# A change to a kernel

A Trainium2 kernel in Tile for eight cores. Each change is traced through the code before it is run; then its result is given, and at the end why.

## The inputs

From the reference program:

~~~python
kernel_name = 'mk_adj_resnorm_d2_adj_r2_eb3365'
~~~

The reference program's inputs, by name, type and shape, before any split over the cores:

~~~text
x: bfloat16 [3072, 128]
adj: bfloat16 [3072, 3072]
L0_gnn_w_h: bfloat16 [384, 128]
L0_gnn_w_hf: bfloat16 [256, 128]
L0_gnn_wq: bfloat16 [2, 128, 128]
L0_gnn_wk: bfloat16 [2, 128, 128]
L0_gnn_wv: bfloat16 [2, 128, 128]
L0_gnn_ffn_w: bfloat16 [2, 128, 128]
L0_gnn_ffn_b: bfloat16 [2, 128]
L1_gnn_W0: bfloat16 [3, 128, 128]
L1_gnn_b0: bfloat16 [128]
L1_gnn_W1: bfloat16 [3, 128, 128]
L1_gnn_b1: bfloat16 [128]
~~~

## The kernel

This version passes the check below.

~~~python
import concourse.bass as bass
from concourse import mybir
from concourse.masks import make_identity
BF = mybir.dt.bfloat16
F32 = mybir.dt.float32
ACT = mybir.ActivationFunctionType
ALU = mybir.AluOpType
R, T, P = 8, 3, 128
GROUPS = [list(range(8))]
ORDER = [(0, 0), (0, 1), (1, 0), (1, 1), (0, 2), (1, 2), (2, 0), (2, 1), (2, 2)]
ORDERED = {mybir.EngineType.PE, mybir.EngineType.Activation, mybir.EngineType.DVE, mybir.EngineType.Pool}
def input_shard_spec():
    return {"adj": (("core_a", "core_b", "hbm"), None)}
def kernel(tc, ins, outs):
    nc = tc.nc
    out = outs[0]
    with (
        tc.sbuf_pool(name="const", bufs=1) as cp,
        tc.sbuf_pool(name="work", bufs=2) as wp,
        tc.psum_pool(name="psum", bufs=2) as pp,
        tc.tile_pool(name="dram", bufs=1, space=bass.MemoryType.DRAM) as dp,
    ):
        Body(tc, nc, ins, out, cp, wp, pp, dp).run()
class Body:
    def __init__(self, tc, nc, ins, out, cp, wp, pp, dp):
        self.tc, self.nc, self.ins, self.out = tc, nc, ins, out
        self.cp, self.wp, self.pp, self.dp = cp, wp, pp, dp
    def c(self, shape, dt, name):
        return self.cp.tile(shape, dt, name=name, tag=name)
    def w(self, shape, dt, name, bufs=2):
        return self.wp.tile(shape, dt, name=name, tag=name, bufs=bufs)
    def bank(self, k, shape, dt, name):
        self.nps = getattr(self, "nps", 0) + 1
        return self.pp.tile(shape, dt, name=f"{name}_{self.nps}", tag=f"ps{self.nps}", bufs=1, offset=2048 * k)
    def big(self, shape, dt, name):
        self.kb = (getattr(self, "kb", -1) + 1) % len(self.slots)
        return self.bank(2 * self.slots[self.kb], shape, dt, name)
    def rot(self, shape, dt, name):
        self.kr = (getattr(self, "kr", -1) + 1) % len(self.rots)
        return self.bank(self.rots[self.kr], shape, dt, name)
    def att_ps(self, shape, dt, name):
        return self.bank(6, shape, dt, name)
    def misc(self, shape, dt, name="misc"):
        self.kmm = (getattr(self, "kmm", -1) + 1) % len(self.miscs)
        return self.bank(self.miscs[self.kmm], shape, dt, name)
    def m1(self, shape, dt, name):
        if self.late:
            self.km = 13 - getattr(self, "km", 6)
            return self.bank(self.km, shape, dt, name)
        return self.misc(shape, dt, name)
    def warm(self, n, rhs, lhs=None):
        ps = self.att_ps([P, 512], F32, "warm")
        for _ in range(n):
            self.nc.tensor.matmul(ps[:, :rhs.shape[-1]], rhs[:, :P] if lhs is None else lhs, rhs, start=True, stop=True)
    def load(self):
        nc, ins = self.nc, self.ins
        self.A = [self.c([P, 3072], BF, f"A{c}") for c in range(T)]
        adj = ins["adj"][:, :].rearrange("(p t) j -> p t j", t=T)
        self.xall = self.c([P, R, T, P], BF, "xall")
        x = ins["x"][:, :].rearrange("(r p t) f -> p r (t f)", r=R, t=T)
        xv = self.xall[:].rearrange("p r t f -> p r (t f)")
        sy, ac = nc.sync, nc.scalar
        for h, q in enumerate((sy, ac)):
            q.dma_start(out=xv[:, h * 4:(h + 1) * 4], in_=x[:, h * 4:(h + 1) * 4])
        self.wh = self.c([P, 3, P], BF, "wh")
        ac.dma_start(out=self.wh[:], in_=ins["L0_gnn_w_h"][:, :].rearrange("(i p) f -> p i f", p=P))
        self.whf = self.c([P, 2, P], BF, "whf")
        ac.dma_start(out=self.whf[:], in_=ins["L0_gnn_w_hf"][:, :].rearrange("(i p) f -> p i f", p=P))
        for h in range(2):
            sy.dma_start(out=self.A[0][:, h * 1536:(h + 1) * 1536], in_=adj[:, 0, h * 1536:(h + 1) * 1536])
        self.nat = {}
        sy.dma_start(out=self.A[1][:], in_=adj[:, 1, :])
        for n in ("wk", "wv", "wq", "ffn_w"):
            self.nat[n] = self.c([P, 2, P], BF, "nat_" + n)
            if n == "ffn_w":
                sy.dma_start(out=self.A[2][:], in_=adj[:, 2, :])
            sy.dma_start(out=self.nat[n][:], in_=ins["L0_gnn_" + n][:, :, :].rearrange("b o f -> o b f"))
        self.fb = self.c([1, 2, P], BF, "fb")
        sy.dma_start(out=self.fb[:], in_=ins["L0_gnn_ffn_b"][:, :].rearrange("(o b) f -> o b f", o=1))
        self.W = {}
        for l in range(2):
            self.W[l] = self.c([P, 3, P], BF, f"W{l}")
            sy.dma_start(out=self.W[l][:], in_=ins[f"L1_gnn_W{l}"][:, :, :].rearrange("k f o -> f k o"))
        self.bb = self.c([1, P], BF, "bb")
        sy.dma_start(out=self.bb[:], in_=ins["L1_gnn_b0"][:].rearrange("(o f) -> o f", o=1))
        sy.dma_start(out=self.b1[0:1, :], in_=ins["L1_gnn_b1"][:].rearrange("(o f) -> o f", o=1))
    def consts(self):
        nc = self.nc
        self.idb = self.c([P, P], BF, "idb")
        self.idf = self.c([P, P], F32, "idf")
        make_identity(nc, self.idb[:])
        make_identity(nc, self.idf[:])
        self.wz = self.c([P, P], BF, "wz")
        nc.vector.memset(self.wz[:], 0.5)
        self.mhalf = self.c([P, 1], F32, "mhalf")
        nc.vector.memset(self.mhalf[:], -0.5)
        self.mone = self.c([P, 1], F32, "mone")
        nc.vector.memset(self.mone[:], -1.0)
        self.xe = self.c([P, P + 1], F32, "xe")
        nc.vector.memset(self.xe[:, P:], (1e-6 * P) ** 0.5)
        self.ones = self.c([2, P], BF, "ones")
        nc.vector.memset(self.ones[:], 1.0)
        iot = self.c([P, 24], mybir.dt.int32, "iot")
        nc.gpsimd.iota(iot[:], pattern=[[1, 24]], base=0, channel_multiplier=0)
        self.iota = self.c([P, 24], F32, "iota")
        nc.gpsimd.tensor_copy(self.iota[:], iot[:])
        self.st = [self.c([P, 9], F32, f"st{i}") for i in range(2 * T)]
        for st in self.st:
            nc.gpsimd.memset(st[:, 6:8], 0.0)
            nc.gpsimd.memset(st[:, 8:9], 1e-5 * P)
        warm = self.c([P, 1], F32, "warmt")
        nc.scalar.activation(warm[:], self.mhalf[:], ACT.Tanh)
        self.warm(26, self.wz[:])
        pid = nc.scalar.partition_id()
        self.xl = self.c([P, T * P], BF, "xl")
        nc.scalar.copy(
            self.xl[:], self.xall[:].rearrange("p r t f -> p r (t f)")[:, bass.ds(pid, 1), :].rearrange("p o f -> p (o f)")
        )
    def setup(self):
        nc = self.nc
        V, S, PE = nc.vector, nc.scalar, nc.tensor
        G = self.att_ps([P, 512], F32, "G")
        for i in range(24):
            s = self.xall[:, i // 3, i % 3, :]
            PE.matmul(G[:, :P], s, s, start=(i == 0), stop=(i == 23))
        Gf = self.c([P, P], F32, "Gf")
        V.tensor_copy(Gf[:], G[:, :P])
        ps = self.rot([P, 3, P], BF, "xlps")
        for c in range(T):
            PE.transpose(ps[:, c, :], self.xl[:, c * P:(c + 1) * P], self.idb[:])
        xlT = self.c([P, 3, P], BF, "xlT")
        xlTf = self.c([P, 3, P], F32, "xlTf")
        S.copy(xlTf[:], ps[:])
        self.adj_quarter(0, 0)
        self.adj_quarter(0, 1)
        gx = self.rot([P, T * P], F32, "Gx")
        for c in range(T):
            PE.matmul(gx[:, c * P:(c + 1) * P], xlTf[:, c, :], Gf[:], start=True, stop=True)
        cn2 = self.c([P, T], F32, "cn2")
        rcn = self.c([P, T], F32, "rcn")
        for c in range(T):
            junk = self.w([P, P], F32, "junk")
            V.tensor_tensor_reduce(junk[:], gx[:, c * P:(c + 1) * P], self.xl[:, c * P:(c + 1) * P], 1.0, 0.0, ALU.mult, ALU.add, cn2[:, c:c + 1])
        nc.gpsimd.tensor_tensor(rcn[:], cn2[:], self.mhalf[:].to_broadcast([P, T]), ALU.pow)
        S.copy(xlT[:], ps[:])
        self.adj_quarter(0, 2)
        self.adj_quarter(0, 3)
        wps = self.rot([P, 4, P], BF, "wtps")
        for i, src in enumerate((self.whf[:, 0, :], self.whf[:, 1, :], self.wh[:, 1, :], self.wh[:, 2, :])):
            PE.transpose(wps[:, i, :], src, self.idb[:])
        wt = self.c([P, 4, P], BF, "wt")
        V.tensor_copy(wt[:], wps[:])
        self.xlT, self.wt = xlT, wt
        self.gxs = self.c([P, T, P], F32, "gxs")
        for c in range(T):
            S.mul(self.gxs[:, c, :], gx[:, c * P:(c + 1) * P], rcn[:, c:c + 1])
    def attw(self, b):
        nc, V = self.nc, self.nc.vector
        ps = self.rot([P, 3, P], BF, f"wt_{b}")
        for i, n in enumerate(("wk", "wv", "wq")):
            nc.tensor.transpose(ps[:, i, :], self.nat[n][:, b, :], self.idb[:])
        wqd = self.c([P, 2, 2, 64], BF, f"wqd{b}")
        wkd = self.c([P, 2, 2, 64], BF, f"wkd{b}")
        wv = self.c([P, P], BF, f"wv{b}")
        hd = [ps[:, i, :].rearrange("p (h d) -> p h d", h=2) for i in (0, 2)]
        for d in range(2):
            V.tensor_copy(wkd[:, :, d, :], hd[0])
        V.tensor_copy(wv[:], ps[:, 1, :])
        for d in range(2):
            V.tensor_copy(wqd[:, :, d, :], hd[1])
        self.wqd.append(wqd)
        self.wkd.append(wkd)
        self.wv.append(wv)
    def ffw(self):
        ps = self.rot([P, 2, P], BF, "ffps")
        for b in range(2):
            self.nc.tensor.transpose(ps[:, b, :], self.nat["ffn_w"][:, b, :], self.idb[:])
        ff = self.c([P, 2, P], F32, "ff")
        self.nc.vector.tensor_copy(ff[:], ps[:])
        self.ffT = [ff[:, b, :] for b in range(2)]
        yield
        ps = self.rot([P, 2], F32, "bbps")
        self.nc.tensor.matmul(ps[:, 0:1], self.bb[:], self.ones[0:1, 0:1], start=True, stop=True)
        self.nc.tensor.matmul(ps[:, 1:2], self.fb[:, 0, :], self.ones[0:1, 0:1], start=True, stop=True)
        self.b0T = self.c([P, 1], F32, "b0T")
        self.nc.vector.tensor_copy(self.b0T[:], ps[:, 0:1])
        self.nfb = self.c([P, 1], F32, "nfb")
        self.nc.vector.tensor_scalar(self.nfb[:], ps[:, 1:2], -1.0, None, ALU.mult)
        yield
        ps = self.rot([P, P], F32, "fbps")
        self.nc.tensor.matmul(ps[:], self.ones[0:1, :], self.fb[:, 1, :], start=True, stop=True)
        self.fbb = self.c([P, P], F32, "fbb")
        self.nfbb = self.c([P, P], F32, "nfbb")
        self.nc.vector.tensor_copy(self.fbb[:], ps[:])
        self.nc.vector.tensor_scalar(self.nfbb[:], ps[:], -1.0, None, ALU.mult)
        yield
        ctr = self.c([P, P], BF, "ctr")
        self.nc.gpsimd.tensor_scalar(ctr[:], self.idb[:], -1.0 / P, None, ALU.add)
        ps = self.rot([P, P], F32, "W2cps")
        self.nc.tensor.matmul(ps[:], ctr[:], self.W2x[0][:], start=True, stop=True)
        self.W2c = self.c([P, P], BF, "W2c")
        self.nc.vector.tensor_copy(self.W2c[:], ps[:])
        yield
    def adj_quarter(self, c, u):
        nc = self.nc
        A = self.A[c][:].rearrange("q (r p t) -> q r t p", r=R, t=T)
        if u == 0:
            self.adjT.append(self.c([P, R, T, P], BF, f"adjT{c}"))
        ps = self.rot([P, 2 * T, P], BF, "adjps")
        for i in range(2):
            for t in range(T):
                nc.tensor.transpose(ps[:, i * T + t, :], A[:, u * 2 + i, t, :], self.idb[:])
        dst = self.adjT[c][:, u * 2:u * 2 + 2, :, :].rearrange("p r t n -> p (r t) n")
        (nc.vector.tensor_copy if u % 2 and (c, u) != (2, 3) else nc.scalar.copy)(dst, ps[:])
    def y_part(self, c, hook=None):
        nc, PE = self.nc, self.nc.tensor
        Y = self.rot([P, P], F32, "Yps")
        for i in range(24):
            if i == 12 and hook:
                hook()
            if c == 0 and i == 12:
                Wps = self.rot([P, 2 * P], F32, "Wps")
                PE.matmul(Wps[:], self.wh[:, 0, :], self.wt[:, 0:2, :].rearrange("p a b -> p (a b)"), start=True, stop=True)
                self.Wf = self.c([P, 2 * P], F32, "Wf")
                nc.vector.tensor_copy(self.Wf[:], Wps[:])
            PE.matmul(Y[:], self.xall[:, i // T, i % T, :], self.adjT[c][:, i // T, i % T, :], start=(i == 0), stop=False)
        PE.matmul(Y[:], self.gxs[:, c, :], self.idf[:], start=False, stop=True)
        Yf = self.w([P, P], F32, "Yf")
        nc.vector.tensor_copy(Yf[:], Y[:])
        self.Yf[c] = Yf
    def f_part(self, c):
        nc, PE, V = self.nc, self.nc.tensor, self.nc.vector
        f0 = self.rot([P, P], F32, "f0")[:]
        PE.matmul(f0, self.wt[:, 2, :], self.xlT[:, c, :], start=True, stop=False)
        PE.matmul(f0, self.Wf[:, :P], self.Yf[c][:], start=False, stop=True)
        r0 = self.w([P, P], F32, "r0")
        V.tensor_scalar(r0[:], f0, 0.0, None, ALU.max)
        f12 = self.rot([P, 2, P], F32, "f12")
        f1, f2 = f12[:, 0, :], f12[:, 1, :]
        PE.matmul(f2, self.wt[:, 3, :], self.xlT[:, c, :], start=True, stop=True)
        PE.matmul(f1, self.Wf[:, P:], self.Yf[c][:], start=True, stop=True)
        t1 = self.w([P, P], F32, "t1")
        V.tensor_tensor(t1[:], r0[:], f1, ALU.mult)
        xh = self.w([P, P], BF, "xTh", bufs=3)
        V.tensor_tensor(xh[:], t1[:], f2, ALU.add)
        xT = self.c([P, P], F32, f"x0_{c}")
        V.tensor_tensor(xT[:], t1[:], f2, ALU.add)
        self.xT[c], self.xh[c] = xT, xh
    def send(self, dst, src, sem, pat):
        self.nsend += 1
        self.cc.remote_dma_broadcast_einops(dst, src, remote_sem=sem, repeat=pat, local_sem=self.s_loc)
        self.sent.append(src)
    def prepare(self, b, c):
        nc, V = self.nc, self.nc.vector
        xh = self.xh[c]
        kk = self.misc([P, 3 * P], F32, "kk")
        for h in range(2):
            nc.tensor.matmul(kk[:, h * P:(h + 1) * P], self.wkd[b][:, h, :, :].rearrange("p a d -> p (a d)"), xh[:], start=True, stop=True)
        nc.tensor.matmul(kk[:, 2 * P:], xh[:], self.wv[b][:], start=True, stop=True)
        kv = self.c([P, 3 * P], BF, f"kv{b}{c}")
        V.tensor_copy(kv[:], kk[:])
        self.send(self.KV[b][c][:], kv[:, :2 * P], self.s_kv[b][c], "R p f -> S p R f")
        self.cc.wait_inc(self.s_kv[b][c], 16, acquire=[self.KV[b][c][:]])
        self.send(self.VV[b][c][:], kv[:, 2 * P:], self.s_vv[b][c], "R p f -> S p R f")
        self.cc.wait_inc(self.s_vv[b][c], 16, acquire=[self.VV[b][c][:]])
        xlo = self.w([P, P], BF, "xTl")
        V.tensor_tensor(xlo[:], self.xT[c][:], xh[:], ALU.subtract)
        yield
        qps = self.misc([P, 2 * P], F32, "qps")
        for h in range(2):
            w = self.wqd[b][:, h, :, :].rearrange("p a d -> p (a d)")
            nc.tensor.matmul(qps[:, h * P:(h + 1) * P], w, xh[:], start=True, stop=False)
            nc.tensor.matmul(qps[:, h * P:(h + 1) * P], w, xlo[:], start=False, stop=True)
        QQ = self.c([P, 2 * P], BF, f"QQ{b}{c}")
        V.tensor_copy(QQ[:], qps[:])
        V.tensor_tensor(QQ[64:, :], qps[64:, :], QQ[64:, :], ALU.subtract)
        self.QQ[b, c] = QQ
        yield
    def epilogue(self, b, c, att):
        nc, V = self.nc, self.nc.vector
        last = (b, c) == (1, T - 1)
        cp = nc.scalar.copy if last else V.tensor_copy
        af = self.w([P, P], F32, "af")
        cp(af[:], att)
        if b == 0:
            xpb = self.w([P, P], F32, "xpb")
            V.tensor_scalar(xpb[:], self.xT[c][:], self.nfb[:], None, ALU.subtract)
        yield 2 if b else 3
        ps = self.m1([P, P], F32, "aT")
        nc.tensor.transpose(ps[:], af[:], self.idf[:])
        aT = self.w([P, P], F32, "aTs")
        cp(aT[:], ps[:])
        yield 1 if b else 2
        z = self.m1([P, P], F32, "z")
        if b == 0:
            nc.tensor.matmul(z[:], self.ffT[b], aT[:], start=True, stop=True)
            xh = self.w([P, P], BF, "xTh", bufs=3)
            V.scalar_tensor_tensor(xh[:], z[:], self.nfb[:], xpb[:], ALU.max, ALU.add)
            xT = self.c([P, P], F32, f"x1_{c}")
            V.scalar_tensor_tensor(xT[:], z[:], self.nfb[:], xpb[:], ALU.max, ALU.add)
            self.xT[c], self.xh[c] = xT, xh
            yield 2
            for _ in self.prepare(1, c):
                yield 2
            xp = self.m1([P, P], F32, "xn1ps")
            nc.tensor.transpose(xp[:], xT[:], self.idf[:])
            xn = self.c([P, P], F32, f"xn1_{c}")
            if c < T - 1:
                V.tensor_tensor(xn[:], xp[:], self.fbb[:], ALU.add)
            else:
                V.tensor_copy(xn[:], xp[:])
            self.xN[c] = xn
            return
        x = self.xe[:, :P] if last else self.c([P, P], F32, f"x2_{c}")
        zm = self.w([P, P], F32, "zm")
        junk = self.w([P, P], F32, "junk")
        fl2 = self.w([P, 1], F32, "fl2")
        rfl = self.w([P, 1], F32, "rfl")
        xb = self.c([P, P], BF, f"xb{c}")
        xn = self.w([P, P], F32, "xn")
        xs = self.c([P, 2 * P], BF, f"xns{c}")
        if last:
            nc.tensor.matmul(z[:], self.ones[0:1, :], self.fb[:, b, :], start=True, stop=False)
            nc.tensor.matmul(z[:], aT[:], self.ffT[b], start=False, stop=True)
            nc.scalar.activation(zm[:], z[:], ACT.Relu)
            nc.gpsimd.tensor_tensor(x[:], zm[:], self.xN[c][:], ALU.add)
            nc.scalar.activation(self.w([P, P + 1], F32, "junke")[:], self.xe[:], ACT.Square, accum_out=fl2[:])
            nc.gpsimd.tensor_tensor(rfl[:], fl2[:], self.mhalf[:], ALU.pow)
            yield 1
            nc.scalar.mul(xn[:], x[:], rfl[:])
        else:
            nc.tensor.matmul(z[:], aT[:], self.ffT[b], start=True, stop=True)
            V.tensor_tensor(zm[:], z[:], self.nfbb[:], ALU.max)
            V.tensor_tensor(x[:], zm[:], self.xN[c][:], ALU.add)
            V.tensor_tensor_reduce(junk[:], x[:], x[:], 1.0, 1e-6 * P, ALU.mult, ALU.add, fl2[:])
            nc.gpsimd.tensor_tensor(rfl[:], fl2[:], self.mhalf[:], ALU.pow)
            yield 3
            V.tensor_scalar(xn[:], x[:], rfl[:], None, ALU.mult)
        nc.gpsimd.tensor_copy(xb[:], x[:])
        yield 1 + c
        ps = self.m1([P, P], F32, "xnT")
        nc.tensor.transpose(ps[:], xn[:], self.idf[:])
        cp(xs[:, :P], ps[:])
        hi, lo = (x[:] for x in self.XN[c])
        self.send(hi, xs[:, :P], self.s_xn[c][0], "R p f -> S p R f")
        if c:
            self.cc.wait_inc(self.s_xn[c][0], 16, acquire=[hi])
        V.tensor_tensor(xs[:, P:], ps[:], xs[:, :P], ALU.subtract)
        self.xns[c] = xs
        self.send(lo, xs[:, P:], self.s_xn[c][1], "R p f -> S p R f")
        if c:
            self.cc.wait_inc(self.s_xn[c][1], 16, acquire=[lo])
        else:
            self.cc.wait_inc(self.s_xn[c][1], 32, acquire=[hi, lo])
        self.send(self.XD[c * R * P:(c + 1) * R * P, :].rearrange("(r p) f -> r p f", r=R), xb[:], self.s_xd, "R p f -> S R p f")
        if last:
            self.cc.wait_inc(self.s_xd, 48, acquire=[self.XD[:, :]])
    def advance(self, g):
        d = next(g, None)
        if d is None:
            self.side.remove(g)
        else:
            self.due[g] = self.half + d
    def halfstep(self):
        self.half += 1
        for g in list(self.side):
            if self.due[g] <= self.half:
                self.advance(g)
    def score(self, un):
        nc = self.nc
        b, c, t, u = un
        sc = self.big([P, 4, 2, P], F32, "sc")
        for i in range(4):
            for h in range(2):
                nc.tensor.matmul(sc[:, i, h, :], self.KV[b][t][:, u * 4 + i, h * P:(h + 1) * P], self.QQ[b, c][:, h * P:(h + 1) * P], start=True, stop=True)
        S = self.w([P, 4, 2, P], BF, "S", bufs=4)
        nc.scalar.activation(S[:], sc[:], ACT.Tanh)
        return S
    def av(self, un, S):
        nc = self.nc
        b, c, t, u = un
        if (b, c) not in self.att:
            self.att[b, c] = self.bank(5 + (b + c) % 2, [P, P], F32, "att")
            self.seen[b, c] = 0
        att = self.att[b, c]
        for i in range(4):
            for h in range(2):
                k = self.seen[b, c]
                self.seen[b, c] += 1
                nc.tensor.matmul(
                    att[:, h * 64:(h + 1) * 64], S[:, i, h, :],
                    self.VV[b][t][:, u * 4 + i, h * 64:(h + 1) * 64],
                    start=(k == 0), stop=(k == 47), skip_group_check=True,
                )
        if self.seen[b, c] == 48:
            g = self.epilogue(b, c, att[:])
            self.side.append(g)
            self.advance(g)
    def unit(self):
        un = self.units.pop(0)
        self.pend.append((un, self.score(un)))
        self.halfstep()
        if len(self.pend) > 2:
            self.av(*self.pend.pop(0))
        self.halfstep()
    def fill(self, n, data, k=3):
        ps = self.bank(k, [P, 512], F32, "fill")
        for _ in range(n):
            self.nc.tensor.matmul(ps[:], self.idb[:], data[:, :512], start=True, stop=True)
    def attention(self):
        while self.units:
            self.unit()
    def cos(self):
        nc, V = self.nc, self.nc.vector
        self.slots = [0, 1, 2]
        self.cand = [self.c([P, T, 8], F32, f"cand{c}") for c in range(T)]
        self.ci = [self.c([P, T, 8], mybir.dt.uint32, f"ci{c}") for c in range(T)]
        self.Zt = [self.c([P, T], F32, f"Zt{c}") for c in range(T)]
        self.kb = 1
        exs = [self.c([P, 1024], BF, f"ex{i}") for i in range(2)]
        def mm(i, ps, *parts):
            c, t = ORDER[i]
            lh, ll = self.xns[c][:, :P], self.xns[c][:, P:]
            hi, lo = self.XN[t]
            for part, u in parts:
                w = slice(u * 4, (u + 1) * 4)
                if part == "hi":
                    nc.tensor.matmul(ps[:, u, :], lh, hi[:, w, :], start=True, stop=False)
                    nc.tensor.matmul(ps[:, u, :], ll, hi[:, w, :], start=False, stop=False)
                else:
                    nc.tensor.matmul(ps[:, u, :], lh, lo[:, w, :], start=False, stop=True)
        def vmax(i, ps):
            c, t = ORDER[i]
            V.max(self.cand[c][:, t, :], ps[:].rearrange("p a b -> p (a b)"))
        def soft(i, ps):
            c, t = ORDER[i]
            nm = self.w([P, 1], F32, "nm")
            nc.scalar.mul(nm[:], self.cand[c][:, t, 0:1], -1.0)
            nc.scalar.activation(exs[i % 2][:], ps[:].rearrange("p a b -> p (a b)"), ACT.Exp, bias=nm[:], scale=1.0, accum_out=self.Zt[c][:, t:t + 1])
        def index(i, ps):
            c, t = ORDER[i]
            V.max_index(self.ci[c][:, t, :], self.cand[c][:, t, :], ps[:].rearrange("p a b -> p (a b)"))
        n = len(ORDER)
        ps = [None] * n
        def scan(i):
            ps[i] = self.big([P, 2, 512], F32, "cosps")
            mm(i, ps[i], ("hi", 0), ("hi", 1), ("lo", 0), ("lo", 1))
        def to(g, mark):
            while next(g) != mark:
                pass
        def zipped(gs, mark):
            gs = list(gs)
            while gs:
                for g in list(gs):
                    if next(g) == mark:
                        gs.remove(g)
        top = {c: self.top3(c) for c in range(T)}
        self.halfstep()
        while self.side:
            self.halfstep()
        scan(0)
        self.av(*self.pend.pop(0))
        self.av(*self.pend.pop(0))
        (tail,) = self.side
        self.late = True
        vmax(0, ps[0])
        self.advance(tail)
        ps[1] = self.big([P, 2, 512], F32, "cosps")
        mm(1, ps[1], ("hi", 0), ("hi", 1))
        index(0, ps[0])
        self.advance(tail)
        soft(0, ps[0])
        self.advance(tail)
        mm(1, ps[1], ("lo", 0), ("lo", 1))
        scan(2)
        vmax(1, ps[1])
        index(1, ps[1])
        self.advance(tail)
        soft(1, ps[1])
        for i in (2, 3):
            if i > 2:
                scan(i)
            vmax(i, ps[i])
            index(i, ps[i])
            soft(i, ps[i])
        g0, g1, g2 = (self.top3(c) for c in range(T))
        scan(4)
        vmax(4, ps[4])
        to(g0, "max")
        index(4, ps[4])
        to(g0, "rank")
        soft(4, ps[4])
        scan(5)
        vmax(5, ps[5])
        to(g0, "pos")
        for _ in range(2):
            next(g0)
        to(g1, "max")
        to(g0, "A")
        index(5, ps[5])
        to(g1, "rank")
        soft(5, ps[5])
        next(g0)
        to(g1, "pos")
        next(g0)
        next(g1)
        next(g1)
        to(g0, "B")
        to(g1, "A")
        scan(6)
        vmax(6, ps[6])
        next(g1)
        next(g0)
        next(g1)
        next(g0)
        to(g1, "B")
        to(g0, "C")
        scan(7)
        vmax(7, ps[7])
        soft(7, ps[7])
        scan(8)
        vmax(8, ps[8])
        next(g1)
        next(g0)
        to(g1, "C")
        index(6, ps[6])
        to(g2, "max")
        to(g0, "S")
        index(7, ps[7])
        soft(6, ps[6])
        to(g0, "D")
        to(g0, "E")
        to(g2, "rank")
        to(g2, "pos")
        index(8, ps[8])
        to(g2, "A")
        next(g1)
        to(g1, "S")
        to(g0, "F")
        soft(8, ps[8])
        self.mid = lambda mark: to(g1, mark)
        self.rest = lambda mark: to(g2, mark)
        self.both = lambda mark: zipped((g0, g1), mark)
    def top3(self, c):
        nc, V = self.nc, self.nc.vector
        cand, Zt = self.cand[c], self.Zt[c]
        cf = cand[:].rearrange("p t e -> p (t e)")
        v8 = self.w([P, 8], F32, "v8")
        V.max(v8[:], cf)
        yield "max"
        nv = self.w([P, 1], F32, "nv")
        nc.scalar.mul(nv[:], v8[:, 0:1], -1.0)
        wt = self.w([P, T], F32, "wtz")
        nc.scalar.activation(wt[:], cand[:, :, 0], ACT.Exp, bias=nv[:], scale=1.0)
        e3 = self.w([P, 3], F32, "e3")
        nc.scalar.activation(e3[:], v8[:, 0:3], ACT.Exp, bias=nv[:], scale=1.0)
        pos = self.w([P, 8], mybir.dt.uint32, "pos")
        V.max_index(pos[:], v8[:], cf)
        yield "rank"
        posf = self.w([P, 3], F32, "posf")
        ofs = self.w([P, 3], mybir.dt.uint32, "ofs")
        if c == T - 1:
            yield "pos"
        V.tensor_copy(posf[:], pos[:, 0:3])
        V.tensor_scalar(ofs[:], pos[:, 0:3], 24, 7, ALU.bitwise_and, ALU.logical_shift_left)
        if c < T - 1:
            yield "pos"
        ci = self.ci[c][:].rearrange("p t e -> p (t e)")
        nb, idxf = [], []
        def pick(k):
            junk = self.w([P, 24], F32, "junk24")
            idxf.append(self.w([P, 1], F32, f"idxf{k}"))
            V.scalar_tensor_tensor(junk[:], self.iota[:], posf[:, k:k + 1], ci, ALU.is_equal, ALU.mult, accum_out=idxf[k][:])
        def gather(k):
            idx = self.w([P, 1], mybir.dt.uint32, f"idx{k}")
            V.tensor_tensor(idx[:], idxf[k][:], ofs[:, k:k + 1], ALU.add)
            g = self.w([P, P], BF, f"nb{k}", bufs=3)
            nc.gpsimd.indirect_dma_start(
                out=g[:], out_offset=None, in_=self.XD[:, :],
                in_offset=bass.IndirectOffsetOnAxis(ap=idx[:], axis=0),
            )
            nb.append(g)
        pick(0)
        yield
        pick(1)
        yield
        gather(0)
        pick(2)
        yield
        gather(1)
        gather(2)
        yield "A"
        Z = self.w([P, 1], F32, "Z")
        jz = self.w([P, T], F32, "jz")
        V.tensor_tensor_reduce(jz[:], wt[:], Zt[:], 1.0, 0.0, ALU.mult, ALU.add, Z[:])
        yield
        rz = self.w([P, 1], F32, "rz")
        V.reciprocal(rz[:], Z[:])
        yield
        nrz = self.w([P, 1], F32, "nrz")
        nc.scalar.mul(nrz[:], rz[:], -1.0)
        cw = self.w([P, 3], F32, "cw")
        cs = self.w([P, 1], F32, "cs")
        nc.scalar.activation(cw[:], e3[:], ACT.Exp, bias=nrz[:], scale=rz[:], accum_out=cs[:])
        yield "B"
        rc = self.w([P, 1], F32, "rc")
        V.reciprocal(rc[:], cs[:])
        yield
        cwn = self.w([P, 3], F32, "cwn")
        V.tensor_scalar(cwn[:], cw[:], rc[:], None, ALU.mult)
        yield
        yield "N"
        dg = self.w([P, 3, P], BF, "dg", bufs=3)
        for k in range(3):
            nc.scalar.mul(dg[:, k, :], self.idb[:], cwn[:, k:k + 1])
        yield "C"
        own = self.bank((6, 7, 6)[c], [P, 3, P], F32, "yps")
        two = self.bank(5, [P, 3, P], F32, "ypsT") if c else own
        y, yT, up = own[:, 0, :], two[:, 1, :], two[:, 2, :]
        xl = self.xl[:, c * P:(c + 1) * P]
        nc.tensor.matmul(y[:], self.idb[:], xl, start=True, stop=False)
        for k in range(3):
            nc.tensor.matmul(y[:], dg[:, k, :], nb[k][:], start=False, stop=(k == 2))
        nc.tensor.matmul(yT[:], xl, self.idb[:], start=True, stop=False)
        for k in range(3):
            nc.tensor.matmul(yT[:], nb[k][:], dg[:, k, :], start=False, stop=(k == 2))
        ys = self.w([P, P], BF, "ysT")
        mv, rs = yield from self.stats(self.st[c], y, lambda: nc.scalar.copy(ys[:], yT[:]))
        yield "S"
        nc.tensor.matmul(up[:], ys[:], self.W2c[:], start=True, stop=True)
        yield "D"
        u = self.c([P, P], BF, f"u0{c}")
        nc.scalar.mul(u[:], up[:], rs[:])
        self.send(self.U[0][c][:], u[:], self.s_u[0][c], "R p f -> S p R f")
        self.cc.wait_inc(self.s_u[0][c], 16, acquire=[self.U[0][c][:]])
        yield "E"
        xb = self.w([P, P], BF, "xcb", bufs=3)
        V.tensor_scalar(xb[:], y[:], mv[:, 0:1], rs[:], ALU.subtract, ALU.mult)
        yield
        x1 = self.c([P, P], F32, f"xr_{c}")
        V.tensor_scalar(x1[:], y[:], mv[:, 0:1], rs[:], ALU.subtract, ALU.mult)
        self.x1[c] = x1
        yield "F"
        ps = self.bank((3, 4, 7)[c], [P, P], BF, "xcT")
        nc.tensor.transpose(ps[:], xb[:], self.idb[:])
        xT = self.c([P, P], BF, f"xcT0{c}")
        nc.scalar.copy(xT[:], ps[:])
        self.xcT[0][c] = xT
        yield "G"
    def stats(self, st, y, also):
        nc, V = self.nc, self.nc.vector
        V.bn_stats(st[:, 0:6], y[:])
        also()
        yield
        mv = self.w([P, 2], F32, "mv", bufs=3)
        V.bn_aggr(mv[:], st[:])
        rs = self.w([P, 1], F32, "rs", bufs=3)
        nc.gpsimd.tensor_tensor(rs[:], mv[:, 1:2], self.mhalf[:], ALU.pow)
        yield
        return mv, rs
    def conv_in(self, l, c, xT):
        nc = self.nc
        self.xcT[l][c] = xT
        up = self.bank((6, 7, 6)[c], [P, P], F32, "ups")
        nc.tensor.matmul(up[:], xT[:], self.W2x[l][:], start=True, stop=True)
        u = self.c([P, P], BF, f"u{l}{c}")
        nc.scalar.copy(u[:], up[:])
        self.send(self.U[l][c][:], u[:], self.s_u[l][c], "R p f -> S p R f")
        self.cc.wait_inc(self.s_u[l][c], 16, acquire=[self.U[l][c][:]])
    def accs(self, base):
        return [dict(ps=self.bank(base + c, [P, P], F32, "acc"), n=0) for c in range(T)]
    def mm(self, a, l, r, last):
        self.nc.tensor.matmul(a["ps"][:], l, r, start=(a["n"] == 0), stop=last)
        a["n"] += 1
    def extra(self, a, pairs):
        for l, r in pairs:
            self.mm(a, l, r, False)
    def parts(self, acc, src, transposed, *order):
        for c, t in order:
            for r in range(R):
                a, s = self.adjT[c][:, r, t, :], src[t][:, r, :]
                l, m = (s, a) if transposed else (a, s)
                self.mm(acc[c], l, m, t == T - 1 and r == R - 1)
    def l1(self):
        nc, V = self.nc, self.nc.vector
        W, U, Y = self.W, self.U, self.Y
        x0, x1 = self.xcT
        def fin_y(l, c, acc):
            y = self.c([P, P], BF, f"yy{l}{c}")
            nc.scalar.copy(y[:], acc[c]["ps"][:])
            self.send(Y[l][c][:], y[:], self.s_y[l][c], "R p f -> S p R f")
            self.cc.wait_inc(self.s_y[l][c], 16, acquire=[Y[l][c][:]])
        def elu(c, acc):
            a = acc[c]["ps"][:]
            e = self.w([P, P], F32, "elu", bufs=3)
            nc.scalar.activation(e[:], a, ACT.Exp, bias=self.b0T[:], scale=1.0)
            e2 = self.w([P, P], F32, "elu2", bufs=3)
            V.tensor_scalar(e2[:], e[:], 1.0, -1.0, ALU.min, ALU.add)
            hT = self.c([P, P], BF, f"xcT1{c}")
            V.scalar_tensor_tensor(hT[:], a, self.b0T[:], e2[:], ALU.add, ALU.max)
            return hT
        def out(c, acc):
            a = acc[c]["ps"][:]
            e = self.w([P, P], F32, "elu", bufs=3)
            nc.scalar.activation(e[:], a, ACT.Exp, bias=self.mone[:], scale=1.0)
            yield
            h = self.w([P, P], F32, "hh", bufs=3)
            V.scalar_tensor_tensor(h[:], e[:], 1.0, a, ALU.min, ALU.max)
            yield
            y = self.w([P, P], F32, "yo", bufs=3)
            V.tensor_tensor(y[:], h[:], self.x1[c][:], ALU.add)
            yield
            st = self.st[T + c]
            V.bn_stats(st[:, 0:6], y[:])
            yield
            mv = self.w([P, 2], F32, "mv3", bufs=3)
            V.bn_aggr(mv[:], st[:])
            rs = self.w([P, 1], F32, "rs3", bufs=3)
            nc.gpsimd.tensor_tensor(rs[:], mv[:, 1:2], self.mhalf[:], ALU.pow)
            yield
            yield
            o = self.c([P, P], BF, f"o{c}")
            V.tensor_scalar(o[:], y[:], mv[:, 0:1], rs[:], ALU.subtract, ALU.mult)
            self.send(self.O[:, :, c, :], o[:], self.s_o[c], "R p f -> S p R f")
            self.cc.wait_inc(self.s_o[c], 16, acquire=[self.O[:, :, c, :]])
            yield
        A = self.accs(0)
        self.parts(A, U[0], False, (0, 0), (1, 0))
        self.mid("D")
        self.fill(3, self.A[0], 4)
        self.parts(A, U[0], False, (2, 0))
        self.fill(4, self.A[0], 4)
        self.rest("B")
        self.rest("N")
        self.mid("E")
        self.rest("C")
        self.rest("S")
        self.mid("F")
        self.rest("D")
        self.rest("E")
        self.parts(A, U[0], False, (0, 1), (1, 1))
        self.both("G")
        self.parts(A, U[0], False, (2, 1))
        for c in (0, 1):
            self.extra(A[c], [(x0[c][:], W[0][:, 1, :])])
        self.rest("F")
        self.parts(A, U[0], False, (0, 2))
        fin_y(0, 0, A)
        self.rest("G")
        self.parts(A, U[0], False, (1, 2))
        fin_y(0, 1, A)
        self.extra(A[2], [(x0[2][:], W[0][:, 1, :])])
        self.parts(A, U[0], False, (2, 2))
        fin_y(0, 2, A)
        B = self.accs(3)
        for c in range(T):
            self.extra(B[c], [(self.W02[0][:], x0[c][:])])
        self.parts(B, Y[0], True, (0, 0), (0, 1), (0, 2))
        h0 = elu(0, B)
        self.parts(B, Y[0], True, (1, 0), (1, 1), (1, 2))
        self.conv_in(1, 0, h0)
        h1 = elu(1, B)
        self.parts(B, Y[0], True, (2, 0), (2, 1), (2, 2))
        self.conv_in(1, 1, h1)
        h2 = elu(2, B)
        C = self.accs(0)
        for c in range(2):
            self.extra(C[c], [(x1[c][:], W[1][:, 1, :])])
        self.parts(C, U[1], False, (0, 0), (1, 0))
        self.conv_in(1, 2, h2)
        self.extra(C[2], [(x1[2][:], W[1][:, 1, :])])
        self.parts(C, U[1], False, (2, 0), (0, 1), (1, 1), (2, 1), (0, 2))
        fin_y(1, 0, C)
        self.parts(C, U[1], False, (1, 2))
        fin_y(1, 1, C)
        self.parts(C, U[1], False, (2, 2))
        fin_y(1, 2, C)
        D = self.accs(3)
        for c in range(T):
            self.extra(D[c], [
                (x1[c][:], self.W02[1][:]), (self.ones[:], self.b1[:]),
            ])
        self.parts(D, Y[1], False, (0, 0), (0, 1), (0, 2))
        g = [out(c, D) for c in range(T)]
        next(g[0])
        self.parts(D, Y[1], False, (1, 0), (1, 1), (1, 2))
        next(g[1])
        self.parts(D, Y[1], False, (2, 0), (2, 1), (2, 2))
        for i in (0, 0, 0, 0, 0, 1, 1, 0, 1, 1, 1, 2, 2, 2, 1):
            next(g[i])
        ov = self.out[:, :].rearrange("(r p t) f -> p r t f", r=R, t=T)
        nc.sync.dma_start(out=ov[:, :, 0:2, :], in_=self.O[:, :, 0:2, :])
        for _ in g[2]:
            pass
        nc.sync.dma_start(out=ov[:, :, 2, :], in_=self.O[:, :, 2, :])
    def run(self):
        nc, tc = self.nc, self.tc
        self.xT, self.xh, self.xN, self.QQ, self.xns, self.x1 = {}, {}, {}, {}, {}, {}
        self.fy, self.Yf, self.att, self.side = {}, {}, {}, []
        self.xcT = [{}, {}]
        self.seen = {}
        self.late = False
        self.due, self.half = {}, 0
        self.miscs = [7, 6]
        self.slots, self.rots = [0, 1], [0, 1, 2, 3, 4, 5]
        self.units = [(b, c, t, u) for b in range(2) for c, t in ORDER for u in range(2)]
        self.pend = []
        self.KV = [[self.c([P, R, 2 * P], BF, f"KV{b}{t}") for t in range(T)] for b in range(2)]
        self.VV = [[self.c([P, R, P], BF, f"VV{b}{t}") for t in range(T)] for b in range(2)]
        self.XN = [[self.c([P, R, P], BF, f"XN{t}{i}") for i in range(2)] for t in range(T)]
        self.XD = self.dp.tile([T * R * P, P], BF, name="XD")
        self.U = [[self.c([P, R, P], BF, f"U{l}{t}") for t in range(T)] for l in range(2)]
        self.Y = [[self.c([P, R, P], BF, f"Y{l}{t}") for t in range(T)] for l in range(2)]
        self.O = self.c([P, R, T, P], BF, "O")
        bufs = [x[:] for b in (*self.KV, *self.VV) for x in b] + [x[:] for g in self.XN for x in g] + [self.XD[:, :]]
        bufs += [x[:] for g in (*self.U, *self.Y) for x in g] + [self.O[:]]
        self.b1 = self.c([2, P], BF, "b1")
        nc.vector.memset(self.b1[:], 1.0)
        self.load()
        with tc.manual_schedule(engines=ORDERED):
            self.consts()
            with tc.collective(replica_groups=GROUPS, shared_outs=bufs, sems=34) as cc:
                self.cc = cc
                s = iter(cc.sems)
                self.s_kv = [[next(s) for _ in range(T)] for _ in range(2)]
                self.s_vv = [[next(s) for _ in range(T)] for _ in range(2)]
                self.s_xn = [(a := next(s), next(s) if t else a) for t in range(T)]
                self.s_xd = next(s)
                self.s_u = [[next(s) for _ in range(T)] for _ in range(2)]
                self.s_y = [[next(s) for _ in range(T)] for _ in range(2)]
                self.s_o = [next(s) for _ in range(T)]
                self.s_loc = next(s)
                self.nsend, self.sent = 0, []
                self.body()
                cc.wait_inc(
                    self.s_loc, self.nsend * nc.gpsimd.remote_dma_broadcast_local_sem_inc,
                    acquire_for_writing=self.sent, block_collective=True,
                )
    def body(self):
        nc = self.nc
        self.adjT, self.wqd, self.wkd, self.wv = [], [], [], []
        self.setup()
        p = [self.prepare(0, c) for c in range(T)]
        self.y_part(0)
        self.adj_quarter(1, 0)
        self.f_part(0)
        self.attw(0)
        self.adj_quarter(1, 1)
        self.adj_quarter(1, 2)
        next(p[0])
        self.adj_quarter(1, 3)
        self.y_part(1)
        self.adj_quarter(2, 0)
        self.f_part(1)
        next(p[0])
        self.adj_quarter(2, 1)
        self.adj_quarter(2, 2)
        next(p[1])
        self.adj_quarter(2, 3)
        self.rots = [4, 5]
        self.unit()
        self.y_part(2, lambda: self.unit())
        self.unit()
        self.rots = [4, 6]
        self.miscs = [7]
        next(p[1])
        self.f_part(2)
        self.rots = [4]
        self.unit()
        self.miscs = [4]
        next(p[2])
        self.miscs = [7]
        self.unit()
        self.W02, self.W2x = [], []
        for l in range(2):
            n = self.c([P, P], BF, f"W02{l}")
            nc.gpsimd.tensor_tensor(n[:], self.W[l][:, 0, :], self.W[l][:, 2, :], ALU.subtract)
            self.W02.append(n)
            n = self.c([P, P], BF, f"W2x{l}")
            nc.gpsimd.tensor_scalar(n[:], self.W[l][:, 2, :], 2.0, None, ALU.mult)
            self.W2x.append(n)
        self.attw(1)
        ff = self.ffw()
        for g in (ff, ff, ff, p[2], ff):
            self.unit()
            next(g)
        self.miscs = [4, 7]
        self.attention()
        self.rots = [4, 5]
        self.cos()
        self.l1()
~~~

## The check

Each version is built for the chip and then run in the instruction-level simulator with its race detector on. The run must end, and the outputs must be finite and agree with the reference within bounds. A version can fail by a data race, a semaphore race, a deadlock, NaN or inf, wrong values, a read of memory that it has not written, or a refusal by the build. The simulator fills memory that was never written with NaN and refuses most reads of bytes that still belong to an earlier tile. Tile gives a tile its slot at its first write; tiles of one tag take their slots in the order in which the code first writes them, while other ready work may be reordered; a deadlock over slots is found when the kernel is built.

## Change 1, to the kernel above

~~~diff
--- before.py
+++ after.py
@@ -286,12 +286,18 @@
             xpb = self.w([P, P], F32, "xpb")
             V.tensor_scalar(xpb[:], self.xT[c][:], self.nfb[:], None, ALU.subtract)
         yield 2 if b else 3
-        ps = self.m1([P, P], F32, "aT")
-        nc.tensor.transpose(ps[:], af[:], self.idf[:])
+        if last:
+            pz = self.m1([P, 2, P], F32, "aT")
+            ps, z = pz[:, 0, :], pz[:, 1, :]
+            nc.tensor.matmul(z, self.ones[0:1, :], self.fb[:, b, :], start=True, stop=False)
+        else:
+            ps = self.m1([P, P], F32, "aT")[:]
+        nc.tensor.transpose(ps, af[:], self.idf[:])
         aT = self.w([P, P], F32, "aTs")
-        cp(aT[:], ps[:])
+        cp(aT[:], ps)
         yield 1 if b else 2
-        z = self.m1([P, P], F32, "z")
+        if not last:
+            z = self.m1([P, P], F32, "z")
         if b == 0:
             nc.tensor.matmul(z[:], self.ffT[b], aT[:], start=True, stop=True)
             xh = self.w([P, P], BF, "xTh", bufs=3)
@@ -320,9 +326,8 @@
         xn = self.w([P, P], F32, "xn")
         xs = self.c([P, 2 * P], BF, f"xns{c}")
         if last:
-            nc.tensor.matmul(z[:], self.ones[0:1, :], self.fb[:, b, :], start=True, stop=False)
-            nc.tensor.matmul(z[:], aT[:], self.ffT[b], start=False, stop=True)
-            nc.scalar.activation(zm[:], z[:], ACT.Relu)
+            nc.tensor.matmul(z, aT[:], self.ffT[b], start=False, stop=True)
+            nc.scalar.activation(zm[:], z, ACT.Relu)
             nc.gpsimd.tensor_tensor(x[:], zm[:], self.xN[c][:], ALU.add)
             nc.scalar.activation(self.w([P, P + 1], F32, "junke")[:], self.xe[:], ACT.Square, accum_out=fl2[:])
             nc.gpsimd.tensor_tensor(rfl[:], fl2[:], self.mhalf[:], ALU.pow)
@@ -345,6 +350,8 @@
         self.send(hi, xs[:, :P], self.s_xn[c][0], "R p f -> S p R f")
         if c:
             self.cc.wait_inc(self.s_xn[c][0], 16, acquire=[hi])
+        if last:
+            yield 1
         V.tensor_tensor(xs[:, P:], ps[:], xs[:, :P], ALU.subtract)
         self.xns[c] = xs
         self.send(lo, xs[:, P:], self.s_xn[c][1], "R p f -> S p R f")
@@ -408,7 +415,7 @@
         for _ in range(n):
             self.nc.tensor.matmul(ps[:], self.idb[:], data[:, :512], start=True, stop=True)
     def attention(self):
-        while self.units:
+        while len(self.units) > 1:
             self.unit()
     def cos(self):
         nc, V = self.nc, self.nc.vector
@@ -455,34 +462,38 @@
                     if next(g) == mark:
                         gs.remove(g)
         top = {c: self.top3(c) for c in range(T)}
+        un = self.units.pop(0)
+        self.pend.append((un, self.score(un)))
         self.halfstep()
         while self.side:
             self.halfstep()
         scan(0)
-        self.av(*self.pend.pop(0))
-        self.av(*self.pend.pop(0))
+        while self.pend:
+            self.av(*self.pend.pop(0))
         (tail,) = self.side
         self.late = True
         vmax(0, ps[0])
+        ps[1] = self.big([P, 2, 512], F32, "cosps")
+        mm(1, ps[1], ("hi", 0))
         self.advance(tail)
-        ps[1] = self.big([P, 2, 512], F32, "cosps")
-        mm(1, ps[1], ("hi", 0), ("hi", 1))
+        mm(1, ps[1], ("hi", 1), ("lo", 0), ("lo", 1))
         index(0, ps[0])
         self.advance(tail)
         soft(0, ps[0])
         self.advance(tail)
-        mm(1, ps[1], ("lo", 0), ("lo", 1))
         scan(2)
         vmax(1, ps[1])
         index(1, ps[1])
         self.advance(tail)
         soft(1, ps[1])
-        for i in (2, 3):
-            if i > 2:
-                scan(i)
-            vmax(i, ps[i])
-            index(i, ps[i])
-            soft(i, ps[i])
+        vmax(2, ps[2])
+        index(2, ps[2])
+        soft(2, ps[2])
+        scan(3)
+        self.advance(tail)
+        vmax(3, ps[3])
+        index(3, ps[3])
+        soft(3, ps[3])
         g0, g1, g2 = (self.top3(c) for c in range(T))
         scan(4)
         vmax(4, ps[4])
~~~

### Trace

1. The hunks in order.
- Epilogue, first hunk: for `last`, `aT` and `z` become two column halves of one tile `pz` of shape [P, 2, P] F32. The bias matmul into `z` moves ahead of the transpose. The separate `z` tile is skipped.
- Second hunk: the bias matmul is removed from its old place.
- Third hunk: a new `yield 1` for `last`, between the `hi` send and the `lo` subtract.
- `attention` stops with one unit left.
- `cos` scores that unit itself, drains `pend` in a loop, and reorders `mm(1)`, the `advance(tail)` calls and the steps for 2 and 3.

No semaphore or SBUF shape changes. PSUM banks may change through `big` and `m1`.

2. Size and names. `pz` takes 2*128*4 = 1024 bytes per partition, within one 2 KiB bank. For `last`, `ps` and `z` are slices used bare. For the others, `ps` is already a slice and `z` is a tile used as `z[:]`. Every path binds both before use, and `ps` is rebound at `xnT`. The names close.

3. Written bits in `pz`. The new order is `matmul(z, ones, fb, start=True, stop=False)`, then `transpose(ps, af, idf)` into the other half, then `matmul(z, aT, ffT, start=False, stop=True)`. The question is whether the bias survives the transpose. The Trainium skill's PSUM page says that a first matmul of a group clears written bits over the whole 2 KiB bank in the quadrants it writes, and that a later non-first matmul overwrites where the bit is clear. The fp32 transposes in `epilogue` write banks that earlier matmuls have used and still give correct results in the passing code, so `nc.tensor.transpose` must begin its own group. All 128 partitions are covered, so the bits of `z` are cleared. The last matmul then overwrites, and row 1 of `ffn_b` is lost for chunk 2. That would be a wrong-value fault on a chip if the bias is not zero. The values of `ffn_b` are not printed.

4. Banks of `m1` for the tail. `late` is set before the tail's second section. `self.km = 13 - 6` gives bank 7 for `pz`, then bank 6 for `xnT`. The `att` tile of (1, 2) is in bank 5 + 3 % 2 = 6. Its only reader is `cp(af[:], att)`, issued in the first advance inside `av`, ahead of `xnT`. No conflict here.

5. Advances of the tail. The first is inside `av` and ends at `yield 2`. The five in `cos` reach, in turn: the yield after `aT`; the yield after `rfl`; `yield 1 + c`; the new yield after the `hi` send; and the end with the `lo` send and the XD wait. The fifth comes after `scan(3)`. `scan(2)` is (1, 0) and `scan(3)` is (1, 1), so neither reads `XN[2]`. `scan(4)` is (0, 2), the first to read it, and follows the fifth advance. The count agrees. `xnT` in bank 6 lives across `scan(3)`, whose banks are examined in step 7.

6. The moved unit. `attention` leaves 1 unit and `pend` holds 2. In `cos` the third is appended and the `while self.pend` loop runs `av` three times. The third makes `seen` 48 and creates the tail. `while self.side` has already emptied the list, so `(tail,) = self.side` unpacks one element.

7. Which bank does the moved score take? `score` calls `self.big`, which steps `self.kb` over `self.slots`. At the head of `cos` stand `self.slots = [0, 1, 2]` and `self.kb = 1`, and both run before `self.score(un)`.
- Before the change, the first `big` in `cos` was `scan(0)`: kb = 2, banks 4 and 5. Then 1→0, 2→1, 3→2, 4→0, 5→1, 6→2, 7→0, 8→1. So `ps[8]` was in banks 2 and 3.
- After it, the score takes kb = 2. `scan(0)` has kb 0, then 1→1, 2→2, 3→0, 4→1, 5→2, 6→0, 7→1, 8→2. So `ps[8]` is in banks 2*2 = 4 and 5.

Every cosine tile has moved by one slot, and `kb` is not corrected for it.

8. Rotation among the cosine tiles. `ps[3]` follows `ps[0]` in slot 0, with `soft(0)` already issued. `ps[4]` follows `ps[1]` with `soft(1)` issued. `ps[6]`, `ps[7]` and `ps[8]` follow 3, 4 and 5, all read by then. The score tile in banks 4 and 5 is read by its Tanh before `ps[2]`. The `att` of (1, 1) in bank 5 was read at its first advance. These close.

9. The cosine tiles against the fixed banks of `top3`. For c = 1, `own` is bank 7 and `two = self.bank(5, ...)`, bank 5. That section begins just after g1's yield "C". The end of `cos` issues: `scan(8)`, `vmax(8)`, `next(g1)`, `next(g0)`, `to(g1, "C")`, then others including `soft(6)` and `index(8)`, then `to(g2, "A")`, `next(g1)`, `to(g1, "S")`, `to(g0, "F")`, and only then `soft(8, ps[8])`. So `next(g1)` first writes `ypsT` in bank 5 while `ps[8]`, now in banks 4 and 5, still has a reader to come. Before the change the holder of 4 and 5 was `ps[6]`, whose `soft(6)` precedes this point.

10. Following the wait. PE's `matmul(yT[:], xl, self.idb[:], start=True...)` needs the space of `ps[8]` released, and the release depends on the Exp in `soft(8)`. That Exp is on Activation. In the same `next(g1)` section, `stats` calls `also()`, that is `nc.scalar.copy(ys[:], yT[:])`, also on Activation and issued before `soft(8)`. Activation is in `ORDERED`, inside `manual_schedule(engines=ORDERED)`, so it keeps code order. The cycle: the copy waits for yT, yT waits for the slot, the slot waits for `soft(8)`, and `soft(8)` stands behind the copy. It does not depend on timing.

11. Remaining fixed banks. g0 uses bank 6 for both, so `two` is `own` there. The `xcT` tiles in 3, 4 and 7 come at "G", after `soft(8)`. g2's bank 5 comes in `l1`. No other new cycle.

12. Weighing. Two faults remain. The bias loss of step 3 shows only when the kernel runs. The slot cycle of step 10 holds on every schedule and is met while the kernel is being built, so it comes first. The forecast is a deadlock over bank 5 between `ps[8]` and g1's `ypsT`; the less likely alternative is that wrong values or a check on the open group in `pz` is reported instead.

Verdict before the run: it deadlocks (chance of passing: 3 in 100).

### Result

The version deadlocked.

~~~text
concourse.bass_interp.DeadlockException: Deadlock detected!
Tile ypsT_116_1848 (needed by I-1853, InstMatmult from kernel.py::635) is waiting for a slot of tag 'ps116' of pool 'psum' (bufs=1); live tiles on the bytes of that tag's free slots: cosps_113_1763.
If tiles on the same bytes must be live at the same time, give one of them other bytes, for example with offset= or a larger ring window.
Core 0, ins I-1854, InstMatmult from kernel.py::637 deadlocked waiting for instruction I-1853, InstMatmult from kernel.py::635 to start in instruction I-1854
Core 0, ins I-1855, InstMatmult from kernel.py::637 deadlocked waiting for instruction I-1854, InstMatmult from kernel.py::637 to start in instruction I-1855
Core 0, ins I-1856, InstMatmult from kernel.py::637 deadlocked waiting for instruction I-1855, InstMatmult from kernel.py::637 to start in instruction I-1856
Core 0, ins I-1859, InstTensorCopy from kernel.py::639 deadlocked waiting for instruction I-1856, InstMatmult from kernel.py::637 to complete in instruction I-1859
Core 0, ins I-1869, InstActivation from kernel.py::445 deadlocked waiting for instruction I-1859, InstTensorCopy from kernel.py::639 to start in instruction I-1869
Core 0, ins I-1870, InstActivation from kernel.py::446 deadlocked waiting for instruction I-1869, InstActivation from kernel.py::445 to complete in instruction I-1870
Core 0, ins I-1874, InstMatmult from kernel.py::684 deadlocked waiting for instruction I-1856, InstMatmult from kernel.py::637 to start in instruction I-1874
Core 0, ins I-1875, InstMatmult from kernel.py::684 deadlocked waiting for instruction I-1874, InstMatmult from kernel.py::684 to start in instruction I-1875
Core 0, ins I-1876, InstMatmult from kernel.py::684 deadlocked waiting for instruction I-1875, InstMatmult from kernel.py::684 to start in instruction I-1876
Core 0, ins I-1877, InstMatmult from kernel.py::684 deadlocked waiting for instruction I-1876, InstMatmult 
~~~

## Trying a fix

Steps 7, 9 and 10 found it: `ypsT_116_1848` waits on `cosps_113_1763`, and I-1859 holds up I-1869; the message is cut. The rotation must start one slot earlier. Step 3's bias loss lies behind it and needs `z` outside the transpose's bank, still written early.

~~~diff
--- before.py
+++ after.py
@@ -287,10 +287,8 @@
             V.tensor_scalar(xpb[:], self.xT[c][:], self.nfb[:], None, ALU.subtract)
         yield 2 if b else 3
+        ps = self.m1([P, P], F32, "aT")[:]
         if last:
-            pz = self.m1([P, 2, P], F32, "aT")
-            ps, z = pz[:, 0, :], pz[:, 1, :]
+            z = self.m1([P, P], F32, "z")[:]
             nc.tensor.matmul(z, self.ones[0:1, :], self.fb[:, b, :], start=True, stop=False)
-        else:
-            ps = self.m1([P, P], F32, "aT")[:]
         nc.tensor.transpose(ps, af[:], self.idf[:])
         aT = self.w([P, P], F32, "aTs")
@@ -424,5 +422,5 @@
         self.ci = [self.c([P, T, 8], mybir.dt.uint32, f"ci{c}") for c in range(T)]
         self.Zt = [self.c([P, T], F32, f"Zt{c}") for c in range(T)]
-        self.kb = 1
+        self.kb = 0
         exs = [self.c([P, 1024], BF, f"ex{i}") for i in range(2)]
         def mm(i, ps, *parts):
~~~

The moved score takes banks 2 and 3, `scan(0)` banks 4 and 5, and `ps[8]` again banks 2 and 3, clear of `ypsT`. The tail's `aT`, `z` and `xnT` take banks 7, 6 and 7. `z` follows the `af` copy out of `att` in bank 6, and no transpose touches its open group. The remaining risk is a hidden ordering fault among the moved tail steps; five advances still finish the tail before `scan(4)`. Chance of passing: 88 in 100.

The patched version passed the check.

The run confirms that the two hunks together pass the check; the patched version was not run on a chip. Starting `kb` one lower cures the slot cycle, with no order added. Scoring the moved unit before the reset of `self.slots` would also mend it. The `z` hunk gives up the shared tile `pz` but keeps the early bias matmul; no run tested it alone, so the bias loss, which the text before the patch states as fact, stays unproven.

## Why change 1 failed

A slot opens only after the last reader of its tile, and `manual_schedule(engines=ORDERED)` keeps Activation in code order, so a copy that needs the slot must not stand ahead of that reader. Before the change, banks 4 and 5 belonged to `ps[6]`, whose `index(6, ps[6])` and `soft(6, ps[6])` come before g1's bank 5 tile, while `ps[8]` lay in banks 2 and 3.

On a chip. The build stops while the instructions are being ordered, so no program exists and nothing reaches a chip.

The trace in hindsight. The forecast was right: a deadlock over bank 5 between `ps[8]` and g1's `ypsT`. Steps 7, 9 and 10 decided it, and they hold.

Step 3's lost bias (written bits in `pz`) stays open. The failing version stopped in the build, and step 3 rests on an inference about how `nc.tensor.transpose` begins its group, which is not printed. The patched version does not have the question, since `z` has its own bank there; its pass does not show that the shared bank would have failed. Step 8 leaves `ps[5]` following `ps[2]` unlisted; `soft(2, ps[2])` precedes `scan(5)`, so that closes as well.

To carry over. When a change alters how many draws a rotating slot counter makes after its reset, for example by moving a call across the line that resets it, recount the slot of every later tile, and compare each with the fixed-bank tiles whose first write comes before that tile's last reader on an ordered engine.
